# A change to a kernel

A Trainium2 kernel in raw Bass. Each change is traced through the code before it is run; then its result is given, and at the end why.

## The inputs

From the reference program:

~~~python
kernel_name = 'mk_adj_ffn_d2_adj_r2_99be3e'
~~~

The reference program's inputs, by name, type and shape:

~~~text
x: float32 [32, 256, 128]
adj: float32 [256, 256]
L0_gnn_bias_in: float32 [256, 128]
L0_gnn_bias_out: float32 [256, 128]
L0_gnn_gate_w_in: float32 [128, 1]
L0_gnn_gate_b_in: float32 [256, 1]
L0_gnn_gate_w_out: float32 [128, 1]
L0_gnn_gate_b_out: float32 [256, 1]
L0_gnn_loop_gate: float32 [128, 1]
L0_ffn_W1: float32 [128, 512]
L0_ffn_b1: float32 [512]
L0_ffn_Wg: float32 [512, 8]
L0_ffn_bg: float32 [8]
L0_ffn_Wd: float32 [8, 512, 128]
L0_ffn_bd: float32 [8, 128]
L1_gnn_Wg0: float32 [128, 128]
L1_gnn_bg0: float32 [128]
L1_gnn_Wg1: float32 [128, 128]
L1_gnn_bg1: float32 [128]
L1_gnn_Wih: float32 [4, 512, 128]
L1_gnn_Whh: float32 [4, 512, 128]
L1_gnn_bih: float32 [4, 512]
L1_gnn_bhh: float32 [4, 512]
L1_ffn_router_w: float32 [8, 128]
L1_ffn_w1: float32 [8, 341, 128]
L1_ffn_w2: float32 [8, 128, 341]
L1_ffn_w3: float32 [8, 341, 128]
~~~

## The kernel

This version passes the check below. Parts that the changes do not touch are left out, as marked.

~~~python
from contextlib import ExitStack, contextmanager
import concourse.bass as bass
from concourse import mybir
P = 128
F32 = mybir.dt.float32
I32 = mybir.dt.int32
U32 = mybir.dt.uint32
ALU = mybir.AluOpType
ACT = mybir.ActivationFunctionType
AX_X = mybir.AxisListType.X
PE_ENGINE = mybir.EngineType.PE
DVE_ENGINE = mybir.EngineType.DVE
# ... lines 13 to 35 left out
def build(nc, x, adj_t, bias_io, gate_w, gate_b, w1, b1, wg, bg, wd, bd, g0_w, g0_b, g1_w, g1_b, wih_t, whh_t, bih, bhh,
          router_t, up_t, down_t, out):
    TOK, D = x.shape
    NTILE = TOK // P
    N = adj_t.shape[0]
    MC = N // P
    E = router_t.shape[1]
    HID = w1.shape[1]
    KH = HID // P
# ... lines 45 to 49 left out
    assert D == P and E == 8 and MC == 2 and MAX_SKIP == 4 and HC * KU == UP
    HALVES = 2
    NH = NTILE // HALVES
    NSLOT0 = -(-(NH + E - 1) // 4) * 4
    NSLOT1 = -(-(2 * NH + E - 1) // 8) * 8
    with ExitStack() as ctx:
# ... lines 56 to 75 left out
        before = sb("before", [P, P])
# ... lines 77 to 83 left out
        adj_sb = sb("adj_sb", [P, MC, N])
        bias_sb = sb("bias_sb", [P, MC, 2, D])
        gw_sb = sb("gw_sb", [P, 3])
        gb_sb = sb("gb_sb", [P, MC, 3])
        w1_sb = sb("w1_sb", [P, HID])
        b1_sb = sb("b1_sb", [P, KH])
        wg_sb = sb("wg_sb", [P, KH, QUAD])
# ... lines 91 to 93 left out
        wd_sb = BIG[:, 0:KH * E * D].rearrange("p (k n) -> p k n", k=KH)
        bd_sb = BIG[:, KH * E * D:(KH + 1) * E * D]
# ... lines 96 to 159 left out
        NA = NTILE // 8
        z_xn, z_xn2, z_tr, z_xt, z_z, z_zb, z_th, z_s, z_us = (
            sem("z_" + n) for n in "normed normed_act transposed copied products zbias tanh gate gate_sum".split())
        a_st, a_ln, a_mixed, a_mul, a_c2, a_c3, a_qs, a_t1, a_x, a_st2 = (
# ... lines 164 to 192 left out
        b1_part, b1_part_sb = sem("b1_partial"), sem("b1_partial_sb")
        NG = NTILE // 4
        Ht = [view(R2, u * KH * BANK, KH, BANK) for u in range(2)]
        EH = E * NH
        part_sb = [view(R2, 2 * KH * BANK + 8 * EH + u * BANK, BANK) for u in range(2)]
# ... lines 198 to 203 left out
        space = {(0, 0): RouteSpace(R2, 2 * KH * BANK), (0, 1): RouteSpace(R2, 2 * KH * BANK),
                 (1, 0): RouteSpace(XS, 0), (1, 1): RouteSpace(R2, 2 * KH * BANK)}
# ... lines 206 to 215 left out
        b2_in = [sem("b2_in0"), sem("b2_in1")]
        b2_tr, b2_xt, b2_h, b2_act, b2_y, b2_yo = (sem("b2_" + n) for n in "tr xt h act y yo".split())
        r2 = HiddenSems(b2_tr, b2_xt, b2_h, b2_act, b2_y)
# ... lines 219 to 224 left out
        c1_xn, c1_ax, c1_axc, c1_h, c1_hb, c1_hr, c1_z, c1_zc, c1_g, c1_f = (
# ... lines 226 to 232 left out
        l_x, l_g, l_act, l_ig, l_fc, l_c, l_tc, l_h = (sem("l_" + n) for n in "x g act ig fc c tc h".split())
# ... lines 234 to 245 left out
        RING = 8
        d2_out = [sem(f"d2_out{i}") for i in range(RING)]
        sl = [view(R3, u * KU * P, KU * P) for u in range(2)]
        hm = [view(R3, (2 + u) * KU * P, KU * P) for u in range(2)]
        lstm_w = [w[:, :, :].rearrange("p s n -> p (s n)") for w in (wih_sb, whh_sb)]
        wst = [BIG[:, j * 2 * UP:(j + 1) * 2 * UP] for j in range(4)]
        wst += [lstm_w[j // 2][:, (j % 2) * 2 * UP:(j % 2 + 1) * 2 * UP] for j in range(4)]
        xe = [view(XS, u * 8 * DR, 8, DR) for u in range(2)]
        yd = [view(R2, i * 8 * D, 8, D) for i in range(RING)]
        NF = NH // 8
        both = [view(R1, i * 16 * D, 8, 2, D) for i in range(NF)]
        y_in = [sem(f"y_in{i}") for i in range(NX)]
        d3_x = sem("d3_x")
        out_sem = sem("out_sem")
        GH = NH // MC
        Fn = F[:, 0:N * GH].rearrange("p (n b) -> p n b", b=GH)
        Fb = F[:, 0:N * GH].rearrange("p (n b) -> p b n", b=GH)
        lstm_steps = []
        for p, parts in ((1, 8), (2, 4), (3, 4), (4, 2)):
            nw = N // p
            edges = [nw * i // parts for i in range(parts + 1)]
            for i in range(0, parts, 2):
                for t in range(p):
                    for s in range(2):
# ... lines 270 to 275 stand in the diff
        def gates_of(t):
            return (0, 2, 1, 3) if t > 0 else (0, 2, 3)
        gates_before, sums_before = [0], [0]
        for step in lstm_steps:
            gates_before.append(gates_before[-1] + len(gates_of(step[1])))
            sums_before.append(sums_before[-1] + (step[1] > 0))
        def inputs_done(n):
            p, t, s, w0, cw = lstm_steps[n]
            done = [m + 1 for m in range(n) if lstm_steps[m][0] == p - 1 and lstm_steps[m][1] == p - 2
                    and lstm_steps[m][3] * (p - 1) < (w0 + cw) * p
                    and w0 * p < (lstm_steps[m][3] + lstm_steps[m][4]) * (p - 1)]
            return max(done) if done else 0
        def sweep(eng, first, end, body, ahead=2, more=False, behind=1):
            for g in range(first, first + ahead):
                body(g, g // 2, g % 2, g == first, False)
            mid = first + ahead
            n = (end - behind - mid) // 2
            if n > 0:
                with eng.Fori(0, n) as h:
                    for j in range(2):
                        body(2 * h + (mid + j), h + (mid + j) // 2, (mid + j) % 2, False, False)
            for g in range(mid + 2 * n, end):
                body(g, g // 2, g % 2, False, g == end - 1 and not more)
        def run_pairs(eng, first, end, body):
# ... lines 300 to 312 left out
        def turns(eng, half, body):
# ... lines 314 to 316 left out
            with eng.Fori(0, NGH // 2 - straight) as h:
                h0 = h + straight
                body(2 * h + (2 * straight + half * NGH), h0)
        def known_below(g, n):
            return isinstance(g, int) and g < n
        NGH = NG // HALVES
        NXH = NX // HALVES
        B2H = NB2 // HALVES
# ... lines 325 to 327 left out
        def _(sp):
            for g in range(NX):
                sp.dma_start(X[:, 8 * g:8 * g + 8, :],
                             x.rearrange("(t p) d -> p t d", p=P)[:, 8 * g:8 * g + 8, :]).then_inc(x_in[g], 16)
                if g == 0:
                    for dst, src in loads_a:
                        sp.dma_start(dst, src).then_inc(wa_in, 16)
            for dst, src in loads_b:
                sp.dma_start(dst, src).then_inc(wb_in, 16)
            for dst, src in loads_w:
                sp.dma_start(dst, src).then_inc(w_in, 16)
            sp.wait_ge(zero_ready, 1)
            sp.wait_ge(w_in, W_ALL)
            for rows in sorted_in + expert_in:
                zv = rows.rearrange("(p n) d -> p (n d)", p=P)
                n = zv.shape[1]
                for i in range(0, n, ZW):
                    sp.dma_start(zv[:, i:min(i + ZW, n)], zero[:, 0:min(ZW, n - i)]).then_inc(zeroed, 16)
            def rows_of(rows, g, n):
                return rows[bass.ds(g * (n * P), n * P), :].rearrange("(t p) d -> p t d", p=P)
            def b2_store(g, k, u):
                half = b2_half[1]
                sp.wait_ge(b2_yo, g + 1)
                sp.dma_start(rows_of(sorted_out[half], g - half * B2H, 4), yb[u]).then_inc(b2_out[u], 16)
            def b2_load(g, u):
                half = b2_half[0]
                if not known_below(g, 2):
                    sp.wait_ge(b2_tr, g - 1)
                sp.dma_start(xs[u][:, 0:4, :], rows_of(sorted_in[half], g - half * B2H, 4)).then_inc(b2_in[u], 16)
            b2_half = [0, 0]
            def b2_both(g, k, u):
# ... lines 359 to 364 stand in the diff
                first = half * B2H
                if half > 0:
                    sp.wait_ge(s_scat[0][half], 16 * NH)
                    b2_half[0] = half
                    for g in range(first, first + 2):
                        b2_both(g, g // 2, g % 2)
                b2_half[1] = half
                run_pairs(sp, first + 2, first + B2H, b2_both)
            for g in range(NB2 - 2, NB2):
                b2_store(g, g // 2, g % 2)
            sp.wait_ge(b2_y, NB2)
            sp.wait_ge(b2_yo, NB2)
            dv = down_sb.rearrange("p (e k d) -> p e k d", k=KU, d=D)
            for k in range(KU):
                sp.dma_start(dv[0:HC, :, k, :],
                             down_t[:, k * HC:(k + 1) * HC, :].rearrange("e p d -> p e d")).then_inc(up_in, 16)
            def d2_load(g):
                half, u = g // D2H, g % 2
                if g >= 2:
                    sp.wait_ge(d2_tr, g - 1)
                    sp.wait_ge(d2_meta, g - 1)
                sp.dma_start(xe[u], rows_of(expert_in[half], g - half * D2H, 8)).then_inc(d2_in[u], 16)
            def d2_weights(g):
                tile_list = tile_e[:, :, :].rearrange("a h s -> a (h s)")
# ... lines 389 to 391 left out
                for j in range(8):
                    if g > 0:
                        sp.wait_ge(d2_h, 8 * g - 7 + j)
                    elif j == 4:
                        sp.wait_ge(l_g, HALVES * gates_before[NL])
                    sp.dma_start(wst[j], up_t[bass.ds(er[j], 1), :, :].rearrange("a p n -> p (a n)")).then_inc(d2_up_in[j], 16)
            def d3_load(half):
                sp.wait_ge(s_scat[1][HALVES - 1], 32 * NH)
                for i in range(RING):
                    sp.wait_ge(d2_out[i], 128 * len(range(i, (half + 1) * D2H, RING)))
                if half > 0:
                    sp.wait_ge(d3_x, 2 * NF)
                for i in range(NF):
                    t0 = half * NH + 8 * i
                    sp.dma_start(both[i], expert_out[PADS + 2 * P * t0:PADS + 2 * P * (t0 + 8), :].rearrange(
                        "(t p k) d -> p t k d", p=P, k=2)).then_inc(y_in[half * NF + i], 16)
            def d3_store(half):
                for i in range(NF):
                    g = half * NF + i
                    sp.wait_ge(d3_x, 2 * g + 2)
                    sp.dma_start(out.rearrange("(t p) d -> p t d", p=P)[:, 8 * g:8 * g + 8, :],
                                 X[:, 8 * g:8 * g + 8, :]).then_inc(out_sem, 16)
            sp.wait_ge(rd.tiles, 1)
            d2_weights(0)
            sp.wait_ge(s_scat[1][0], 32 * NH)
            d2_load(0)
            d2_load(1)
            for g in range(1, ND2):
                if g + 1 < ND2:
                    if g + 1 == D2H:
                        sp.wait_ge(s_scat[1][1], 32 * NH)
# ... lines 423 to 430 left out
            sp.wait_ge(out_sem, 16 * NX)
        @block.gpsimd
        def _(pool):
# ... lines 434 to 456 left out
            def ln_finish(lo, hi, negated, done):
                me, ve, mo, vo = (ST[:, lo:hi, i] for i in (1, 2, 4, 5))
                s, d, v, t = (ln_p[:, i, 0:hi - lo] for i in range(4))
                guess = ln_pi[:, 0:hi - lo]
                pool.tensor_tensor(s, me, mo, ALU.add)
                pool.tensor_tensor(d, me, mo, ALU.subtract)
                step(pool.tensor_tensor(v, ve, vo, ALU.add))
                pool.tensor_scalar(MEAN[:, lo:hi], s, 0.5, None, ALU.mult)
                pool.tensor_scalar(v, v, 1.0 / D, LN_EPS, ALU.mult, ALU.add)
                step(pool.tensor_scalar(d, d, 0.5, None, ALU.mult))
                step(pool.tensor_tensor(d, d, d, ALU.mult))
                step(pool.tensor_tensor(v, v, d, ALU.add))
                step(pool.tensor_scalar(guess, v.bitcast(I32), -0.5, float(RSQRT_MAGIC), ALU.mult, ALU.add))
                y = guess.bitcast(F32)
                for i in range(3):
                    step(pool.tensor_tensor(t, y, y, ALU.mult))
                    step(pool.tensor_tensor(t, t, v, ALU.mult))
                    step(pool.tensor_scalar(t, t, -0.5, 1.5, ALU.mult, ALU.add))
                    ins = pool.tensor_tensor(RSTD[:, lo:hi], y, t, ALU.mult)
                    if i < 2 or negated:
                        step(ins)
                    y = RSTD[:, lo:hi]
                if negated:
                    step(pool.tensor_tensor(t, MEAN[:, lo:hi], RSTD[:, lo:hi], ALU.mult))
                    ins = pool.tensor_scalar(NMR[:, lo:hi], t, -1.0, None, ALU.mult)
                ins.then_inc(done, 1)
# ... lines 483 to 489 stand in the diff
                pool.wait_ge(r.tiles, half + 1)
                if half == 0:
# ... lines 492 to 497 stand in the diff
                            in_=src[:, t - half * NH, :], in_offset=None).then_inc(s_scat[layer][half], 16)
            def gather(half):
                done = (half + 1) * B2H
                pool.wait_ge(b2_out[0], 16 * (done - done // 2))
# ... lines 502 to 507 stand in the diff
            def rows_home(i):
                pool.wait_ge(d2_yo, i + 1)
                pool.indirect_dma_start(
                    out=expert_out, out_offset=bass.IndirectOffsetOnAxis(ap=slot_row[:, i:i + 1], axis=0),
                    in_=yd[i // 8 % RING][:, i % 8, :], in_offset=None).then_inc(d2_out[i // 8 % RING], 16)
            for half in range(HALVES):
                scatter(0, half, rb, 1)
            for half in range(HALVES):
                gather(half)
            for half in range(HALVES):
                scatter(1, half, rd, 2)
            for i in range(8 * ND2):
                rows_home(i)
        @block.scalar
        def _(act):
            def copy_xt(r, g, u):
                act.wait_ge(r.tr, g + 1)
                act.activation(xt[u][:, 0:BANK], bank[u][:, :], ACT.Copy).then_inc(r.xt, 1)
            act.wait_ge(wa_in, WA_ALL)
            def z_norm(g):
                act.wait_ge(a_ln, batch_of(g, LN_BATCHES) + 1)
                for t in range(8 * g + 4, 8 * g + 8):
                    ins = act.activation(XN[:, t, :], X[:, t, :], ACT.Identity, scale=RSTD[:, t:t + 1], bias=NMR[:, t:t + 1])
# ... lines 531 to 541 left out
            def a_gated(g, first, end):
                if first == 0:
                    act.wait_ge(z_s, batch_of(g, GATE_BATCHES) + 1)
                    if g > 0:
                        act.wait_ge(a_t1, g)
                for j in range(first, end):
                    t = 8 * g + j % 8
                    if j < 8:
                        ins = act.activation(q2[:, j, :], bias_sb[:, j % MC, 1, :], ACT.Copy, scale=sg[:, t, 1:2])
# ... lines 551 to 554 left out
                    elif j == 15:
# ... lines 556 to 572 left out
            def b1_gelu(b, c):
                act.wait_ge(rb.h, KH * b + c + 1)
                if c == 0 and b >= 2:
                    act.wait_ge(b1_part, b - 1)
                act.activation(Ht[b % 2][:, c, :], bank[2 + c % 2][:, :], ACT.Gelu, bias=b1_sb[:, c:c + 1]).then_inc(rb.act, 1)
            def b1_part_copy(b):
                act.wait_ge(b1_part, b + 1)
                if b >= 2:
                    act.wait_ge(rb.lg, b - 1)
                act.activation(part_sb[b % 2], bank[6][:, :], ACT.Copy).then_inc(b1_part_sb, 1)
            def route_copies(layer, r, half):
                w = space[layer, half]
                act.wait_ge(r.ranks, half + 1)
                act.activation(flat(w.rank), bank[1][:, 0:EH], ACT.Copy)
                act.activation(flat(w.tot), bank[1][:, EH:2 * EH], ACT.Copy).then_inc(r.ranks_sb, 1)
            def route_exp(layer, r, half):
                w = space[layer, half]
                act.wait_ge(r.flat, 2 * half + 1)
                act.activation(w.w1, w.w2, ACT.Exp).then_inc(r.flat, 1)
            b1_copy(0)
            b1_copy(1)
            z_norm(4)
            z_norm(5)
            for p in range(NA):
                g = p + 2
                for c in range(KH):
                    b1_gelu(2 * p, c)
                    if p < 2 and c == 1:
# ... lines 601 to 607 stand in the diff
                    if c == 0 and g < NA:
                        a_gated(g, 14, 16)
                    if p < 2 and c == 0:
                        z_copy(5 + 2 * p)
                    if c == 1:
                        b1_part_copy(2 * p)
                        if p < 2:
                            z_tanh(2 + p)
                        if p == 0:
                            z_norm(6)
                            z_norm(7)
                    if c == 2 and p == NA // HALVES:
                        route_copies(0, rb, 0)
                    if c >= 2 and p + 1 < NA:
                        b1_copy(2 * p + c)
                if p == NA // HALVES:
                    route_exp(0, rb, 0)
            b1_part_copy(NG - 1)
            copy_xt(r2, 0, 0)
            def hidden_body(r, routed):
                def body(g, k, u, first, last):
                    for c in range(KH):
                        act.wait_ge(r.h, KH * g + c + 1)
                        if c == 0 and not known_below(g, 2):
# ... lines 632 to 640 left out
            for half in range(HALVES):
# ... lines 642 to 655 left out
                for n, (p, t, s, w0, cw) in enumerate(lstm_steps):
                    c = cw * GH
                    steps0, gates0 = half * NL, half * gates_before[NL]
                    if n >= 2:
                        act.wait_ge(l_h, steps0 + n - 1)
# ... lines 661 to 666 left out
                act.wait_ge(l_h, (half + 1) * NL)
# ... lines 668 to 673 left out
                act.wait_ge(t_x, (half + 1) * NGH)
# ... lines 675 to 702 left out
        def _(pe):
# ... lines 704 to 711 left out
            for m in range(MC):
                mm = pe.matmul(bank[3][:, 0:N], ones[:, :], adj_sb[:, m, :], start=(m == 0), stop=(m == MC - 1))
# ... lines 714 to 730 left out
            def a_mix(g, nch):
                xv = XN[:, 8 * g:8 * g + 8, :].rearrange("p (b c) d -> p b c d", c=MC)
# ... lines 733 to 736 left out
                for m in range(MC):
                    mm = pe.matmul(bank[4 + nch][:, :].rearrange("p (b d) -> p b d", d=D),
                                   adj_sb[:, m, nch * P:(nch + 1) * P], xv[:, :, m, :],
                                   start=(m == 0), stop=(m == MC - 1))
                mm.then_inc(a_mixed, 1)
            z_transposes(0)
            for nch in range(MC):
# ... lines 744 to 751 left out
            for nch in range(MC):
# ... lines 753 to 760 left out
            def hidden(r, g, u):
                pe.wait_ge(r.xt, g + 1)
                for c in range(KH):
                    if not known_below(g, 1):
                        pe.wait_ge(r.act, KH * (g - 1) + c + 1)
                    pe.matmul(bank[2 + c][:, :], w1_sb[:, c * P:(c + 1) * P], xt[u][:, 0:BANK],
                              start=True, stop=True).then_inc(r.h, 1)
            def rank(layer, r, half):
                m = flat(space[layer, half].mask)
# ... lines 770 to 772 left out
            def b1_transposes(b):
                pe.wait_ge(rb.xn, b // 2 + 1)
                pe.wait_ge(z_xt, min(8 + 4 * (b // 2), 2 * NA) - 1 + b % 2)
# ... lines 776 to 780 left out
            def b1_up(b, c):
                n = KH * b + c
# ... lines 783 to 788 left out
            def b1_partial(b):
                if b > 0:
                    pe.wait_ge(b1_part_sb, b)
                else:
                    pe.wait_ge(z_zb, 2)
                for c in range(KH):
                    pe.wait_ge(rb.act, KH * b + c + 1)
                    mm = pe.matmul(bank[6][c * QUAD:(c + 1) * QUAD, :], wg_sb[:, c, :], Ht[b % 2][:, c, :],
                                   start=True, stop=True, tile_position=(0, c * QUAD))
                mm.then_inc(b1_part, 1)
            def b1_logits(b):
                pe.wait_ge(b1_part_sb, b + 1)
                if b > 0:
                    pe.wait_ge(rb.st, b)
                if b in (0, 2):
                    pe.wait_ge(z_zb, 3 + b // 2)
                for j in range(4):
                    mm = pe.matmul(bank[7][:, j * E:(j + 1) * E], part_sb[b % 2][:, j * P:(j + 1) * P], pick[:, :],
                                   start=True, stop=True)
                mm.then_inc(rb.lg, 1)
            pe.wait_ge(wb_in, WB_ALL)
            pe.wait_ge(bga_ready, 1)
            for b in range(2):
                b1_transposes(b)
# ... lines 813 to 830 stand in the diff
                if p < 2:
                    z_products(4 + b)
                    z_transposes(5 + b)
                b1_up(b + 1, 0)
                b1_up(b + 1, 1)
                b1_partial(b)
                if p < 2:
                    z_products(5 + b)
                b1_up(b + 1, 2)
                if p == NA // HALVES:
                    rank(0, rb, 0)
                if p + 1 < NA:
                    b1_transposes(b + 2)
                b1_up(b + 1, 3)
                if p == NA // HALVES:
                    pe.wait_ge(rb.ranks_sb, 1)
                if p + 1 < NA:
                    b1_transposes(b + 3)
                b1_logits(b)
            b1_partial(NG - 1)
            b1_logits(NG - 1)
            pe.wait_ge(rb.xt, NG)
            pe.wait_ge(a_mul, NA)
            pe.wait_ge(rb.st, NG)
            pe.wait_ge(w_in, W_ALL)
            transposes4(0, 0, r2, xs, (b2_in[0], 16))
            def b2_pe(g, k, u, first, last):
# ... lines 858 to 867 left out
                for c in range(KH):
                    pe.wait_ge(b2_act, KH * g + c + 1)
                    for j in range(4):
                        mm = pe.matmul(bank[6 + u][:, j * P:(j + 1) * P], Ht[u][:, c, j * P:(j + 1) * P],
                                       wd_sb[:, c, bass.ds(er[j] * D, D)],
                                       start=(c == 0 and j == 0), stop=(c == KH - 1), skip_group_check=True)
                mm.then_inc(b2_y, 1)
            sweep(pe, 0, NB2, b2_pe)
            for half in range(HALVES):
                if half == 0:
                    pe.wait_ge(b2_yo, NB2)
                def turn(g0, h0):
                    for u in range(2):
                        pe.wait_ge(c1_xn, g0 + u + 1)
                        for b in range(2):
                            for m in range(MC):
                                mm = pe.matmul(bank[4 * u][:, b * N:(b + 1) * N], xn[u][:, MC * b + m, :], adj_sb[:, m, :],
                                               start=(m == 0), stop=(m == MC - 1))
                        mm.then_inc(c1_ax, 1)
                    for u in range(2):
                        pe.wait_ge(c1_axc, g0 + u + 1)
                        pe.matmul(bank[4 * u + 1][:, :], g0_sb[:, :], axt[u], start=True, stop=True).then_inc(c1_h, 1)
# ... lines 890 to 895 left out
                    for u in range(2):
                        pe.wait_ge(c1_zc, g0 + u + 1)
                        wait_from(pe, c1_f, g0)
                        for b in range(2):
                            for m in range(MC):
                                mm = pe.matmul(bank[4 * u + 3][:, b * N:(b + 1) * N], zs[u][:, MC * b + m, :], adj_sb[:, m, :],
                                               start=(m == 0), stop=(m == MC - 1))
                        mm.then_inc(c1_g, 1)
                turns(pe, half, turn)
                pe.wait_ge(c1_f, (half + 1) * NGH)
                pe.wait_ge(c1_zc, (half + 1) * NGH)
                for n, (p, t, s, w0, cw) in enumerate(lstm_steps):
                    c = cw * GH
                    steps0, gates0 = half * NL, half * gates_before[NL]
# ... lines 910 to 912 left out
                    if t == 0 and inputs_done(n) > 0:
                        pe.wait_ge(l_h, steps0 + inputs_done(n))
# ... lines 915 to 919 left out
                    if t > 0:
                        pe.wait_ge(l_h, steps0 + n - 1)
# ... lines 922 to 932 left out
                pe.wait_ge(t_x, (half + 1) * NGH)
# ... lines 934 to 959 left out
            def d2_up(i, j, u, g, straight):
# ... lines 961 to 963 left out
                for part in range(2):
                    for c in range(KU):
                        mm = pe.matmul(bank[2 + 2 * (j % 2) + part][0:HC, c * P:(c + 1) * P],
                                       wst[j][:, part * UP + c * HC:part * UP + (c + 1) * HC],
# ... lines 968 to 999 left out
        def _(dve):
            def L(ins):
                link(dve, ins)
            def ln_finish(lo, hi):
                me, ve, mo, vo = (ST[:, lo:hi, i] for i in (1, 2, 4, 5))
                s, d, v, t = (ln_t[:, i, 0:hi - lo] for i in range(4))
                dve.tensor_tensor(s, me, mo, ALU.add)
                dve.tensor_tensor(d, me, mo, ALU.subtract)
                L(dve.tensor_tensor(v, ve, vo, ALU.add))
                dve.tensor_scalar(MEAN[:, lo:hi], s, 0.5, None, ALU.mult)
                dve.tensor_scalar(v, v, 1.0 / D, LN_EPS, ALU.mult, ALU.add)
                L(dve.tensor_tensor(d, d, d, ALU.mult))
                L(dve.scalar_tensor_tensor(v, d, 0.25, v, ALU.mult, ALU.add))
                guess = ln_i[:, 0:hi - lo]
                L(dve.tensor_scalar(guess, v.bitcast(I32), -0.5, float(RSQRT_MAGIC), ALU.mult, ALU.add))
                y = guess.bitcast(F32)
                for i in range(3):
                    L(dve.tensor_tensor(t, y, y, ALU.mult))
                    L(dve.scalar_tensor_tensor(t, t, -0.5, v, ALU.mult, ALU.mult))
                    L(dve.scalar_tensor_tensor(RSTD[:, lo:hi], t, 1.5, y, ALU.add, ALU.mult))
                    y = RSTD[:, lo:hi]
            def normalise(g, n, dst, done, step_sem, count):
                dve.tensor_tensor(dst, X[:, bass.ds(g * n, n), :], bcast(MEAN[:, bass.ds(g * n, n)], 2, D),
                                  ALU.subtract).then_inc(step_sem, 1)
                dve.wait_ge(step_sem, count + 1)
                dve.tensor_tensor(dst, dst, bcast(RSTD[:, bass.ds(g * n, n)], 2, D), ALU.mult).then_inc(done, 1)
            def z_stats(g):
                dve.wait_ge(x_in[g], 16)
                for t in range(8 * g, 8 * g + 8):
                    ins = dve.bn_stats(ST[:, t, :], X[:, t, :])
                ins.then_inc(a_st, 1)
            def norm_tiles(first, end, done):
                for t in range(first, end):
                    ins = dve.tensor_scalar(XN[:, t, :], X[:, t, :], MEAN[:, t:t + 1], RSTD[:, t:t + 1], ALU.subtract, ALU.mult)
                ins.then_inc(done, 1)
            def z_norm(g):
                dve.wait_ge(a_ln, batch_of(g, LN_BATCHES) + 1)
                norm_tiles(8 * g, 8 * g + 4, z_xn)
            def z_gate(i):
                first, end = GATE_BATCHES[i]
                lo, hi, n = 8 * first, 8 * end, 8 * (end - first)
                dve.wait_ge(z_z, end)
                dve.tensor_tensor(zb[:, lo:hi, :].rearrange("p (b c) k -> p b c k", c=MC),
                                  bank[gate_bank(first)][:, 3 * lo:3 * hi].rearrange("p (b c k) -> p b c k", c=MC, k=3),
                                  bcast(gb_sb[:, :, :], 1, n // MC), ALU.add).then_inc(z_zb, 1)
                dve.wait_ge(z_th, i + 1)
# ... lines 1046 to 1059 stand in the diff
                                                   us[:, 8 * g + j:8 * g + j + 1], t1[:, j, :], ALU.mult, ALU.add)
                ins.then_inc(a_mul, 1)
            def a_finish(g):
                dve.wait_ge(a_mul, g + 1)
                dve.wait_ge(a_c3, g + 1)
                dve.tensor_tensor(t1, t1, q3, ALU.add).then_inc(a_t1, 1)
                dve.wait_ge(a_t1, g + 1)
                xv = X[:, 8 * g:8 * g + 8, :]
                dve.scalar_tensor_tensor(xv, t1, 0.0, xv, ALU.max, ALU.add).then_inc(a_x, 1)
                dve.wait_ge(a_x, g + 1)
                for t in range(8 * g, 8 * g + 8):
# ... lines 1071 to 1079 stand in the diff
            def b1_store(b):
                dve.wait_ge(rb.lg, b + 1)
                dve.tensor_tensor(LG[:, 4 * b:4 * b + 4, :], bank[7][:, 0:4 * E].rearrange("p (j e) -> p j e", e=E),
                                  bcast(bg_sb[:, :], 1, 4), ALU.add).then_inc(rb.st, 1)
            dve.wait_ge(const_ready, 1)
            z_stats(0)
            z_stats(1)
            z_stats(2)
            z_norm(0)
            for g in range(3, 6):
                z_stats(g)
            dve.wait_ge(wa_in, WA_ALL)
            z_gate(0)
            z_stats(6)
# ... lines 1094 to 1100 stand in the diff
            dve.tensor_scalar(bga_sb[:, :], bank[3][:, 0:N], g0b_sb[:, 0:1], None, ALU.mult).then_inc(bga_ready, 1)
            b1_norm(0)
# ... lines 1103 to 1109 stand in the diff
                normalise(g, 4, xn[u][:, 0:4, :], r.xn, ns, 2 * g)
                dve.wait_ge(r.xn, g + 1)
                dve.tensor_copy(XR[:, bass.ds(4 * (g - half_now[0] * NGH), 4), 0:D], xn[u][:, 0:4, :]).then_inc(ns, 1)
            def route(r, half, ns):
                g0 = half * NGH
                for g in range(g0, g0 + 2):
                    norm_rows(r, g, g % 2, ns)
                def body(g, k, u, first, last):
                    if not last:
                        dve.wait_ge(r.tr, g + 1)
                        dve.wait_ge(ns, 2 * g + 2)
                        norm_rows(r, g + 2, u, ns)
                    dve.wait_ge(r.lg, g + 1)
                    dve.tensor_copy(LG[:, bass.ds(4 * g, 4), :],
                                    bank[6 + u][:, 0:4 * E].rearrange("p (j e) -> p j e", e=E)).then_inc(r.st, 1)
                sweep(dve, g0, g0 + NGH - 2, body, 2, more=True)
                for g in range(g0 + NGH - 2, g0 + NGH):
                    body(g, g // 2, g % 2, False, True)
            class Places:
                def __init__(self, layer, half, r, K, nslot):
                    self.w, self.half, self.r, self.K, self.nslot = space[layer, half], half, r, K, nslot
                    self.lo, self.hi = half * NH, (half + 1) * NH
                def begin(self):
                    w, r, half = self.w, self.r, self.half
                    lg = LG[:, self.lo:self.hi, :]
                    top, key, e_of_t = wts[:, 0, :], wts[:, 1, :], "p e t -> p t e"
                    dve.wait_ge(r.st, (half + 1) * NGH)
                    L(dve.tensor_reduce(top, lg, AX_X, ALU.max))
                    dve.tensor_tensor(by_token(w.w2), lg, bcast(top, 2, E), ALU.subtract).then_inc(r.flat, 1)
                    lg_e = lg.rearrange("p t e -> p e t")
                    for k in range(self.K):
                        if k == 1:
                            L(dve.scalar_tensor_tensor(w.cum, w.oh[0], -3e38, lg_e, ALU.mult, ALU.add))
                            lg_e = w.cum
                            L(dve.tensor_reduce(top, w.cum.rearrange(e_of_t), AX_X, ALU.max))
                        L(dve.tensor_tensor(w.oh[k], lg_e, bcast(top, 1, E), ALU.is_equal))
                        L(dve.tensor_tensor(w.oh[k], w.oh[k], bcast(rank_e[:, :], 2, NH), ALU.mult))
                        L(dve.tensor_reduce(key, w.oh[k].rearrange(e_of_t), AX_X, ALU.max))
                        if k == 0 and self.K == 2:
                            dve.tensor_scalar(wts[:, 2, :], key, -1.0, float(E), ALU.mult, ALU.add)
                        L(dve.tensor_tensor(w.oh[k], bcast(rank_e[:, :], 2, NH), bcast(key, 1, E), ALU.is_equal))
                    if self.K == 2:
                        ins = dve.tensor_tensor(w.mask, w.oh[0], w.oh[1], ALU.add)
                    else:
                        ins = dve.tensor_copy(w.mask, w.oh[0])
                    ins.then_inc(r.mask, 1)
# ... lines 1156 to 1194 left out
                    for k in range(self.K):
                        L(dve.tensor_tensor(w.w2, w.oh[k], w.w1, ALU.mult))
                        L(dve.tensor_reduce(dest_f[:, k, :], w.w2.rearrange("p e t -> p t e"), AX_X, ALU.add))
                def finish(self):
                    w, nslot, half, K = self.w, self.nslot, self.half, self.K
                    L(dve.tensor_copy(dest_i[:, 0:K, self.lo:self.hi], dest_f[:, 0:K, :]))
                    L(dve.tensor_tensor(w.tcmp[:, 0:nslot, :], bcast(iota_s[:, 0:nslot], 2, E),
                                        bcast(small[:, 3, :], 1, nslot), ALU.is_ge))
                    L(dve.tensor_reduce(te[:, half, 0:nslot], w.tcmp[:, 0:nslot, :], AX_X, ALU.add))
                    L(dve.tensor_scalar(te[:, half, 0:nslot], te[:, half, 0:nslot], float(E - 1), None, ALU.min))
                    tl = tile_e[:, :, :].rearrange("a h s -> a (h s)")[:, half * nslot:(half + 1) * nslot]
                    dve.tensor_copy(tl, te[:, half, 0:nslot]).then_inc(self.r.tiles, 1)
                    dve.wait_ge(self.r.tiles, half + 1)
                def part(self, i):
                    if i == 0:
                        self.weights()
                    elif i == 1:
                        self.counts()
                    elif i == 2:
                        self.places()
                    elif i == 3:
                        self.finish()
            in_b = [Places(0, half, rb, 1, NSLOT0) for half in range(HALVES)]
            assert NH <= NL - 3 and HALVES == 2
# ... lines 1219 to 1242 stand in the diff
            L(dve.tensor_tensor(lb_sb[:, :], bih_sb[:, :], bhh_sb[:, :], ALU.add))
            def b3_tile(t):
                if t % 8 == 0:
                    dve.wait_ge(s_gath[t // 8], 16 * 8)
                dve.scalar_tensor_tensor(X[:, t, :], XN[:, t, :], GT[:, t:t + 1], X[:, t, :], ALU.mult,
                                         ALU.add).then_inc(b3_x, 1)
                if t % 2 == 1:
                    dve.wait_ge(b3_x, t + 1)
                    for q in (t - 1, t):
                        dve.bn_stats(ST[:, q, :], X[:, q, :]).then_inc(b3_t, 1)
            def b3_finish(half):
                dve.wait_ge(b3_t, (half + 1) * NH)
                ln_finish(half * NH, (half + 1) * NH)
            def b2_dve(g, k, u, first, last):
                tile_list = tile_e[:, :, :].rearrange("a h s -> a (h s)")
                _, er = nc.values_load_multi_w_load_instructions(
                    tile_list[0:1, bass.ds(4 * g, 4)], engines=[DVE_ENGINE], min_val=0, max_val=E - 1,
                    skip_runtime_bounds_check_because="clamped to the last expert where it is computed")
                dve.wait_ge(b2_y, g + 1)
                if not known_below(g, 2):
                    dve.wait_ge(b2_out[u], 16 * k)
                for j in range(4):
                    ins = dve.tensor_tensor(yb[u][:, j, :], bank[6 + u][:, j * P:(j + 1) * P],
                                            bd_sb[:, bass.ds(er[j] * D, D)], ALU.add)
# ... lines 1267 to 1273 left out
            for i in range(4):
                in_b[HALVES - 1].part(i)
            sweep(dve, 0, NB2, b2_dve, 2, behind=4)
            for half in range(HALVES):
                def turn(g0, h0):
# ... lines 1279 to 1281 left out
                    for u in range(2):
                        dve.wait_ge(c1_h, g0 + u + 1)
# ... lines 1284 to 1295 left out
                for n, (p, t, s, w0, cw) in enumerate(lstm_steps):
# ... lines 1297 to 1299 left out
                    steps0, seen = half * NL, half * gates_before[NL] + gates_before[n]
# ... lines 1301 to 1303 left out
                    else:
# ... lines 1305 to 1307 left out
                        dve.wait_ge(l_ig, 2 * (half * sums_before[NL] + sums_before[n]) + 2)
# ... lines 1309 to 1311 left out
                    if t == p - 1:
                        dve.tensor_tensor(nodes_of(p, t, w0, cw), go.rearrange("p (w b) -> p w b", b=GH),
                                          tc.rearrange("p (w b) -> p w b", b=GH), ALU.mult).then_inc(l_h, 1)
                    else:
                        dve.tensor_tensor(hst[s][:, 0:c], go, tc, ALU.mult).then_inc(l_h, 1)
                    if half > 0 and n % 2 == 1:
                        in_d[half - 1].part(n // 2)
                    if half == 0 and n < NH:
                        b3_tile(NH + n)
                    if half == 0 and n == NL - 3:
# ... lines 1322 to 1334 left out
                dve.wait_ge(t_ln, (half + 1) * NGH)
                ln_finish(half * NH, (half + 1) * NH)
                dve.wait_ge(t_x, (half + 1) * NGH)
# ... lines 1338 to 1340 left out
                in_d[half].begin()
# ... lines 1342 to 1369 left out
            for g in range(ND2):
                dve.wait_ge(d2_meta, g + 1)
                for j in range(8):
# ... lines 1373 to 1378 left out
                    if j % 2 == 1 and g == 0:
                        in_d[HALVES - 1].part(j // 2)
# ... lines 1381 to 1390 left out
def layouts(i):
    import numpy as np
    c = np.ascontiguousarray
    N = i["adj"].shape[0]
    E, H, C = i["L1_ffn_w1"].shape
    S, G4, Dh = i["L1_gnn_Wih"].shape
# ... lines 1397 to 1428 left out
~~~

## The check

Each version is built for the chip and then run in the instruction-level simulator with its race detector on. The run must end, and the outputs must be finite and agree with the reference within bounds. A version can fail by a data race, a semaphore race, a deadlock, NaN or inf, wrong values, a read of memory that it has not written, or a refusal by the build. The simulator fills memory that was never written with NaN and refuses most reads of bytes that still belong to an earlier tile.

## Change 1, to the kernel above

~~~diff
--- before.py
+++ after.py
@@ -270,6 +270,7 @@
                         lstm_steps.append((p, t, s, edges[i + s], edges[i + s + 1] - edges[i + s]))
         NL = len(lstm_steps)
         assert all(cw * GH <= BANK for p, t, s, w0, cw in lstm_steps)
+        SCATTER_STEP = 8
         def nodes_of(p, t, w0, cw):
             first = w0 * p + t
             return Fn[:, first:first + (cw - 1) * p + 1:p, :]
@@ -359,6 +360,7 @@
                 b2_load(g, u)
                 b2_store(g - 2, k - 1, u)
             sp.wait_ge(s_scat[0][0], 16 * NH)
+            sp.wait_ge(a_t1, NA)
             b2_load(0, 0)
             b2_load(1, 1)
             for half in range(HALVES):
@@ -483,7 +485,7 @@
             for first, end in LN_BATCHES:
                 pool.wait_ge(a_st, end)
                 ln_finish(8 * first, 8 * end, True, a_ln)
-            for g in range(1, NA):
+            for g in range(1, NA - 1):
                 pool.wait_ge(a_st2, g + 1)
                 ln_finish(8 * g, 8 * g + 8, False, a_rstd)
             def scatter(layer, half, r, K):
@@ -492,6 +494,10 @@
                     pool.wait_ge(zeroed, ZEROS)
                 rows, src = (sorted_in, XN[:, half * NH:(half + 1) * NH, :]) if layer == 0 else (expert_in, XR)
                 for t in range(half * NH, (half + 1) * NH):
+                    if (layer, half) == (0, 1):
+                        pool.wait_ge(b2_h, KH * 2 + 7 * (t - NH) // 8)
+                    elif (layer, half) == (1, 0):
+                        pool.wait_ge(l_h, NL + SCATTER_STEP + (NL - 1 - SCATTER_STEP) * t // NH)
                     for k in range(K):
                         pool.indirect_dma_start(
                             out=rows[half], out_offset=bass.IndirectOffsetOnAxis(ap=dest_i[:, k, t:t + 1], axis=0),
@@ -502,6 +508,13 @@
                 pool.wait_ge(b2_out[1], 16 * (done // 2))
                 pool.wait_ge(s_scat[0][half], 16 * NH)
                 for t in range(half * NH, (half + 1) * NH):
+                    i = t - half * NH
+                    if half == 0:
+                        pool.wait_ge(b2_h, KH * (B2H + 1) + 7 * i // 8)
+                    elif i < 3 * NGH:
+                        pool.wait_ge(c1_h, i // 3 + 1)
+                    else:
+                        pool.wait_ge(l_h, i - 3 * NGH + 1)
                     pool.indirect_dma_start(
                         out=XN[:, t, :], out_offset=None, in_=sorted_out[half],
                         in_offset=bass.IndirectOffsetOnAxis(ap=dest_i[:, 0, t:t + 1], axis=0)).then_inc(s_gath[t // 8], 16)
@@ -601,7 +614,7 @@
                         z_copy(4 + 2 * p)
                     if g < NA:
                         a_gated(g, *((0, 4), (4, 8), (8, 11), (11, 14))[c])
-                    if c == 2 and p > 0:
+                    if c == (0 if p == NA // HALVES else 2) and p > 0:
                         b1_part_copy(2 * p - 1)
                 for c in range(KH):
                     b1_gelu(2 * p + 1, c)
@@ -813,18 +826,22 @@
             for p in range(NA):
                 b = 2 * p
                 b1_up(b, 0)
+                if p == NA // HALVES:
+                    b1_partial(b - 1)
                 if p + 2 < NA:
                     a_mix(p + 2, 0)
                 b1_up(b, 1)
+                if p == NA // HALVES:
+                    b1_logits(b - 1)
                 if p + 2 < NA:
                     a_mix(p + 2, 1)
                 if p < 2:
                     z_transposes(4 + b)
                 b1_up(b, 2)
-                if p > 0:
+                if p > 0 and p != NA // HALVES:
                     b1_partial(b - 1)
                 b1_up(b, 3)
-                if p > 0:
+                if p > 0 and p != NA // HALVES:
                     b1_logits(b - 1)
                 if p == 1:
                     pe.wait_ge(rb.st, b)
@@ -1046,14 +1063,15 @@
                 dve.tensor_scalar(sg[:, lo:hi, :], th[:, lo:hi, :], 0.5, 0.5, ALU.mult, ALU.add).then_inc(z_s, 1)
                 dve.wait_ge(z_s, i + 1)
                 dve.tensor_tensor(us[:, lo:hi], sg[:, lo:hi, 0], sg[:, lo:hi, 1], ALU.add).then_inc(z_us, 1)
-            def a_scaled(g):
-                dve.wait_ge(a_mixed, MC * g + MC)
+            def a_bias(g):
                 dve.wait_ge(z_us, batch_of(g, GATE_BATCHES) + 1)
                 dve.wait_ge(a_c2, g + 1)
                 for j in range(8):
                     ins = dve.scalar_tensor_tensor(t1[:, j, :], bias_sb[:, j % MC, 0, :], sg[:, 8 * g + j, 0:1], q2[:, j, :],
                                                    ALU.mult, ALU.add)
                 ins.then_inc(a_qs, 1)
+            def a_sum(g):
+                dve.wait_ge(a_mixed, MC * g + MC)
                 dve.wait_ge(a_qs, g + 1)
                 for j in range(8):
                     ins = dve.scalar_tensor_tensor(t1[:, j, :], bank[4 + j % MC][:, j // MC * D:(j // MC + 1) * D],
@@ -1071,9 +1089,9 @@
                     ins = dve.bn_stats(ST[:, t, :], X[:, t, :])
                 ins.then_inc(a_st2, 1)
             def b1_norm(g):
-                if g == 0:
-                    dve.wait_ge(a_st2, 1)
-                    ln_finish(0, 8)
+                if g in (0, NA - 1):
+                    dve.wait_ge(a_st2, g + 1)
+                    ln_finish(8 * g, 8 * g + 8)
                 else:
                     dve.wait_ge(a_rstd, g)
                 norm_tiles(8 * g, 8 * g + 8, rb.xn)
@@ -1094,7 +1112,8 @@
             z_stats(7)
             for g in range(1, 4):
                 z_norm(g)
-            a_scaled(0)
+            a_bias(0)
+            a_sum(0)
             a_finish(0)
             dve.wait_ge(wb_in, WB_ALL)
             dve.wait_ge(row_sums, 1)
@@ -1103,7 +1122,8 @@
             z_norm(4)
             z_norm(5)
             z_gate(1)
-            a_scaled(1)
+            a_bias(1)
+            a_sum(1)
             a_finish(1)
             half_now = [0]
             def norm_rows(r, g, u, ns):
@@ -1219,24 +1239,30 @@
             in_d = [Places(1, half, rd, 2, NSLOT1) for half in range(HALVES)]
             for p in range(NA):
                 if p > 0:
-                    b1_store(2 * p - 1)
-                if p == NA // HALVES:
-                    in_b[0].begin()
-                if p + 2 < NA:
-                    a_scaled(p + 2)
+                    b1_store(2 * p - 2)
+                if p == NA // HALVES + 1:
+                    for i in range(3):
+                        in_b[0].part(i)
                 if p + 1 < NA:
                     b1_norm(p + 1)
-                if p < 2:
-                    z_gate(2 + p)
+                if p == NA // HALVES:
+                    b1_store(2 * p - 1)
+                    in_b[0].begin()
+                if p == NA // HALVES + 1:
+                    in_b[0].part(3)
+                if p + 2 < NA:
+                    a_bias(p + 2)
+                    a_sum(p + 2)
+                if p > 0 and p != NA // HALVES:
+                    b1_store(2 * p - 1)
                 if p == 0:
                     z_norm(6)
                     z_norm(7)
                 if p + 2 < NA:
                     a_finish(p + 2)
-                if p > NA // HALVES and p <= NA // HALVES + 2:
-                    in_b[0].part(2 * (p - NA // HALVES) - 2)
-                    in_b[0].part(2 * (p - NA // HALVES) - 1)
-                b1_store(2 * p)
+                if p < 2:
+                    z_gate(2 + p)
+            b1_store(NG - 2)
             b1_store(NG - 1)
             in_b[1].begin()
             dve.wait_ge(w_in, W_ALL)
~~~

### Trace

1. The hunks in order.
 - `SCATTER_STEP = 8`: a constant.
 - SP gains `sp.wait_ge(a_t1, NA)` before `b2_load(0, 0)`, which fills `xs`.
 - Pool's `a_rstd` loop becomes `range(1, NA - 1)` (`RSTD`, `MEAN`, `a_rstd`).
 - `scatter` gains waits on `b2_h` for (0,1) and on `l_h` for (1,0).
 - `gather` gains waits on `b2_h`, `c1_h` and `l_h`.
 - ACT: at p = NA/2 `b1_part_copy(2p-1)` moves from c = 2 to c = 0 (bank 6, `part_sb`).
 - PE: at p = NA/2 `b1_partial(b-1)` and `b1_logits(b-1)` move up (banks 6, 7).
 - DVE: `a_scaled` is split into `a_bias` and `a_sum` (`t1`, banks 4, 5).
 - `b1_norm(NA-1)` runs `ln_finish` on DVE.
 - The DVE loop over p is reordered (`b1_store`, `in_b[0]` parts, `z_gate`).

2. Sizes. `z_stats(7)`, `z_norm(7)` and the loops fit NA = 8, hence NTILE = 64, NH = 32, NG = 16, NGH = 8. The four-entry tuple indexed by c gives KH = 4. NSLOT0 = ceil(39/4)*4 = 40. A b2 batch reads four slots (`tile_list[0:1, bass.ds(4 * g, 4)]`) from the padded `sorted_in`, so B2H = 10 and NB2 = 20. LSTM steps: 8 + 8 + 12 + 8 gives NL = 36, which agrees with `NH <= NL - 3`.

3. Scatter (0,1): can it wait for a batch that itself needs this scatter? The wait is `KH * 2 + 7 * (t - NH) // 8`: 8 at t = 32, 22 at t = 48 (8 + 14), 8 + 217//8 = 35 at t = 63. With eight batches per half the limit would be 32 and this would hang. B2H is 10, so half 0 supplies up to 40, and 35 is the third chunk of g = 8. SP loads g = 2..9 in `run_pairs(sp, first + 2, first + B2H, b2_both)` before it waits for `s_scat[0][1]`, and has stored g = 0..7 by then. DVE at g = 8 needs `b2_out[0]` at 64, the stores of 0, 2, 4 and 6, all of which are made. So chunk 35 arrives without half 1.

4. Gather 0 waits `44 + 7 * i // 8`, from 44 to 71. The value 71 is in g = 17, below 80. It comes after scatter (0,1) on the Pool queue, so batches 10 and up can load. The left-out tail of `b2_dve` may hold `b3_tile` calls. Even with eight tiles at each of g = 16..19 (`behind=4`), the needed values 50, 57, 64 and 71 lie in g = 12, 14, 15 and 17, each below the g at which DVE would wait. No cycle appears in the printed lines.

5. Gather 1: for i < 24 it waits `c1_h >= i // 3 + 1`, at most 8, which half 0 of the c1 turns supplies (NGH = 8). For i = 24..31 it waits `l_h` 1..8. DVE consumes these in `b3_tile(NH + n)`: n = 0 needs `c1_h` 3, n = 24 needs `l_h` 8, and by then `l_h` has had 24 increments issued. No cycle.

6. Scatter (1,0): `NL + 8 + 27 * t // 32` runs from 44 to 70, below 2*NL = 72. `rd.tiles` comes from `in_d[0].part(3)` at n = 7 of half 1, after `l_h` step 44. The scatters finish late and read `XR`, which the second half's `norm_rows` rewrites. The guard for that rewrite would stand in left-out lines; the scatter was asynchronous before as well, and DVE can reach 70 without this scatter.

7. `a_rstd`: Pool now serves g = 1..6, and `b1_norm(g)` waits `a_rstd >= g` only for those. For g = 7, DVE waits `a_st2 >= 8`, which `a_finish(7)` supplies at p = 5, and norm(7) runs at p = 6. Inside `ln_finish`, `RSTD` is written under `L(...)` and `MEAN` is followed by many linked operations. `ln_t` is the name DVE already uses and `ln_p` is Pool's. Closed. Pool reaches scatter (0,0) once `a_st2` is 7, at DVE p = 4.

8. DVE order of stores: p = 1 does 0 and 1, p = 4 does 6 and 7, p = 5 does 8 and 9, p = 7 does 12 and 13, and the tail does 14 and 15. Each occurs once, ascending. PE `b1_logits(b)` waits `rb.st >= b`. Does PE deadlock at p = 1 with `pe.wait_ge(rb.st, b)` = 2? DVE first does `b1_store(0)`, norm(2), `a_bias(3)` and `a_sum(3)`. The last needs `a_mixed` 8, and `a_mix(3, 1)` is issued on PE before that wait. Then `b1_store(1)` needs `rb.lg` 2, and `b1_logits(1)` is also earlier. No cycle.

9. `z_gate(2)` now follows `a_finish(2)`. That needs `a_c3` 3 from ACT's `a_gated(2, 14, 16)` at odd c = 0, before ACT's `z_tanh(2)` at c = 1. PE `b1_logits(0)` waits `z_zb` 3 only at the end of p = 0, after `z_products(5)`. The same chain holds for `z_gate(3)` and `b1_logits(2)`. `a_bias(4)` at p = 2 comes after `z_gate(2)`.

10. p = 4. PE: up(8,0), then `b1_partial(7)` waits `b1_part_sb` 7 (ACT p = 3) and `rb.act` 32 (gelu(7,3), end of ACT p = 3). ACT: gelu(8,0), `a_gated(6, 0, 4)` with `a_t1` 6 from DVE p = 3, then part_copy(7) with `b1_part` 8 and `rb.lg` 6. PE `b1_logits(7)` waits `rb.st` 7, which is `b1_store(6)`, first on DVE at p = 4. Then `b1_store(7)` and `begin` (`rb.st` 8), and `rank` later on PE. Bank 6 is rewritten by partial(8) only after `b1_part_sb` 8, and `Ht[1]` by gelu(9) only after `b1_part` 8. Banks and buffers stay guarded.

11. p = 5: parts 0 to 2 need ACT's `route_exp`, at the end of ACT p = 4. Its predecessors there are copies of transposes 10 and 11, which need `rb.xn` 6, done by DVE norm(5) at p = 4. norm(6) needs `a_rstd` 6. Part 3 then raises `rb.tiles`. `XN` groups 0..3 are written long before scatter (0,0) reads them. norm(6) rewrites `XN` group 6 after `a_sum(6)` waited for `a_mixed` 14, so the mixing matmul has finished reading.

12. `a_bias(g)` writes `t1` without the bank wait. The previous reader of `t1` is closed by `dve.wait_ge(a_x, g + 1)` in `a_finish`, and `a_sum` still waits `a_mixed` before reading banks 4 and 5, and `a_qs` before reading `t1`.

13. Scatter (0,0) may now finish before `a_finish(7)`. Could `b2_load(0, 0)` overwrite gating scratch? The new SP wait demands `a_t1` 8, after which `q2` and `q3` have no reader. `t1` is still read once more, up to `a_x`. If `xs` shared bytes with `t1` this would race; the views of `xs` and `t1` are left out. The printed code also uses `a_t1` as ACT's release of `q2`, which suits a wait protecting that scratch. The `in_b[0]` fields lie in `R2` from `2 * KH * BANK`, below `part_sb` at `+ 8 * EH`, and were live beside `part_sb` before.

14. No printed line yields a cycle, a missing producer or an unguarded bank. Every new wait tests a semaphore whose printed increments come from one engine, with a reachable value. The riskiest new access is the early load into `xs`, closed by `sp.wait_ge(a_t1, NA)` unless `xs` lies over `t1`; the next is the value 35 in scatter (0,1), closed by B2H = 10. The forecast is a pass, with the unseen aliasing as the remaining doubt.

Verdict before the run: it passes the check (chance of passing: 77 in 100).

### Result

The version passed the check. It also gave the right result on a Trainium2 chip.

## Why change 1 passed

A near version failed with a data race:

~~~text
RaceCondition: Single-core race (core 0)
WRITE(sb_XS) without proper synchronization with prior op READ(sb_XS) which is DVE instruction #402, but this WRITE is only synchronized with DVE instructions through #401. The current op is SDMA packets on HWDGE queue of SP (qSPDynamicHW) engines 0,1,2,3,4,5,6,7,8,9,10,11,12,13,14,15 (#57 on engine 0).
[cut]
~~~

From that version to this one:

~~~diff
--- before.py
+++ after.py
@@ -361,4 +361,5 @@
                 b2_store(g - 2, k - 1, u)
             sp.wait_ge(s_scat[0][0], 16 * NH)
+            sp.wait_ge(a_t1, NA)
             b2_load(0, 0)
             b2_load(1, 1)
~~~

The place where this change could most easily break is SP's first load into `xs`. In the kernel before the change, two orders kept it behind the gating work. Pool's loop to `NA` waited for `a_st2` 8, raised by `a_finish(7)`, before any scatter. DVE also issued `in_b[0].part(3)` at p = 6, after `a_finish(7)` at p = 5.

The change removes both. Pool stops at `a_st2` 7, and `part(3)` runs at p = 5 ahead of `a_bias(7)`. Scatter (0,0) can therefore complete while DVE still has gating scratch to read, and `s_scat[0][0]` no longer covers those reads.

The near version lacks only `sp.wait_ge(a_t1, NA)`. Its message names an SP DMA write to `sb_XS` against the read by DVE #402, ordered only through #401. The pair is likely `b2_load` and the read of `q2` in `a_bias(7)`; the message does not name the view.

With the wait, SP holds until `a_finish(7)` completes `dve.tensor_tensor(t1, t1, q3, ALU.add).then_inc(a_t1, 1)`, the eighth increment. The reads of `q2` and `q3` come before it. The deciding rule, from the message, is that a DMA write must be synchronised with every earlier DVE read of the bytes.

The trace in hindsight. The forecast was right. Step 13 decided it: it saw that scatter (0,0) may finish before `a_finish(7)` and that `a_t1` 8 leaves `q2` and `q3` without a reader. No step that the forecast rests on is false. Step 5 undercounts by one: at n = 24 the step has already issued its own `l_h` increment before `b3_tile(NH + n)`, so 25 are issued, which changes nothing. The near run confirms the hazard, and its message places a DVE read in `sb_XS`, which fits gating data lying there.

Step 13's doubt about `t1` is settled in the simulator: `t1` is read again after `a_t1` 8, and no race was reported. Steps 4, 6 and 13 rested partly on left-out lines (the tail of `b2_dve`, the guard on `XR`, the views of `xs` and `t1`). The pass shows no deadlock or reported race there. `B2H` = 10 in steps 2 and 3 was inferred from the slot count.

To carry over. When a change starts a stage earlier by dropping a wait or moving its producer forward, list every buffer that the stage's first DMA overwrites, and check that a remaining wait covers the last read of whatever else uses those bytes.
